# Two adaptive-norm layers: Mamba with experts, then linear attention with experts

A Trainium2 kernel in raw Bass, and a series of changes to it. Each change is traced through the code, then its result is given.

The kernel runs 16 batches through two layers in consecutive blocks; each block gives the sync, scalar, GPSIMD, tensor and vector engines their own instruction streams. Each sweep is a two-stage software pipeline: `step(a, b)` interleaves, slot by slot, the first half of one batch with the second half of the batch before it, and a `Fori` loop covers the middle batches. Within a block, order between engines comes from semaphores: a `Signal` turns a batch and a count into the threshold `batch * self.per + n`, and a `Chain` orders dependent vector instructions. Some PSUM banks are shared through rings, where each use names the signal and count that free its bank for a later use. Intermediate results pass between the two sweeps through internal DRAM tensors.

## The inputs

The reference program's inputs, by name, type and shape:

~~~text
L0_attn_x: float32 [16, 512, 128]
L0_attn_in_proj_w: float32 [128, 512]
L0_attn_conv_w: float32 [4, 1, 256]
L0_attn_conv_b: float32 [256]
L0_attn_x_proj_w: float32 [256, 48]
L0_attn_dt_proj_w: float32 [16, 256]
L0_attn_dt_proj_b: float32 [256]
L0_attn_A_log: float32 [256, 16]
L0_attn_D: float32 [256]
L0_attn_out_proj_w: float32 [256, 128]
L0_ffn_gate_w: float32 [8, 128]
L0_ffn_w1: float32 [8, 128, 512]
L0_ffn_b1: float32 [8, 512]
L0_ffn_w2: float32 [8, 512, 128]
L0_ffn_b2: float32 [8, 128]
L0_c: float32 [16, 128]
L0_wmod: float32 [128, 768]
L1_attn_Wq: float32 [128, 16, 64]
L1_attn_Wk: float32 [128, 16, 64]
L1_attn_Wv: float32 [128, 16, 64]
L1_attn_Wo: float32 [16, 64, 128]
L1_attn_proj: float32 [64, 64]
L1_attn_W1: float32 [128, 512]
L1_attn_b1: float32 [512]
L1_attn_W2: float32 [512, 128]
L1_attn_b2: float32 [128]
L1_attn_ln1_g: float32 [128]
L1_attn_ln1_b: float32 [128]
L1_attn_ln2_g: float32 [128]
L1_attn_ln2_b: float32 [128]
L1_ffn_gate_w: float32 [16, 128]
L1_ffn_w1: float32 [16, 64, 128]
L1_ffn_w2: float32 [16, 128, 64]
L1_ffn_sfc1: float32 [256, 128]
L1_ffn_sfc2: float32 [256, 128]
L1_ffn_sfc3: float32 [128, 256]
L1_c: float32 [16, 128]
L1_wmod: float32 [128, 768]
~~~

## The kernel

This version passes the check below. Parts that the changes do not touch are left out, as marked.

~~~python
from contextlib import ExitStack
import concourse.bass as bass
from concourse import mybir
F32 = mybir.dt.float32
BF16 = mybir.dt.bfloat16
U32 = mybir.dt.uint32
ALU = mybir.AluOpType
ACT = mybir.ActivationFunctionType
AX = mybir.AxisListType
RMAX = bass.bass_isa.ReduceOp.max
P = 128
NB, T, D = 16, 512, 128
J = T // P
DI = 256
G = DI // P
NS = 16
RK = DI // 16
TAPS = 4
PAD = TAPS - 1
E0, FF = 8, 512
FC = FF // P
H, DH = 16, 64
HD = H * DH
PR = HD // P
VW = P + 1
E1, HE = 16, 64
MC = E1 * HE // P
SC = 256 // P
EPS_MOD = 1e-5
EPS_ENC = 1e-6
EPS_FEAT = 1e-6
DN = float(DH) ** -0.25
DIAG = DN * DN / 2.0
BIG = 3.0e38
def columns(parts):
    at, where = 0, {}
    for name, n in parts:
        where[name] = (at, n)
        at += n
    return where, at
KEEP, KEEP_N = columns([("ident", P), ("iota", E1), ("wv", HD)])
ONCE, ONCE_N = columns([("wmod0", 6 * D), ("wmod1", 6 * D), ("c0", NB), ("c1", NB),
                        ("wkT", HD), ("wqT", HD), ("proj", P)])
ONE, ONE_N = columns([("inw", 2 * DI), ("convw", G * TAPS), ("convb", G), ("xw", G * P), ("dtw", DI),
                      ("dtb", G), ("alog", G * NS), ("dskip", G), ("outw", G * D), ("gate", E0),
                      ("w1", E0 * FF), ("b1", E0 * FC), ("w2", E0 * FF), ("b2", J * D), ("wk", HD)])
TWO, TWO_N = columns([("wq", HD), ("wo", HD), ("w1", FF), ("b1", FC), ("w2", FF), ("b2", T),
# ... lines 48 to 50 left out
    def __init__(self, sem, per):
        self.sem, self.per = sem, per
    def __call__(self, batch, n):
        return self.sem, batch * self.per + n
class Chain:
    def __init__(self, eng, signal):
        self.eng, self.signal, self.n, self.batch = eng, signal, 0, None
    def begin(self, batch):
        assert self.n in (0, self.signal.per), (self.n, self.signal.per)
        self.n, self.batch = 0, batch
    def step(self, ins):
        self.n += 1
        ins.then_inc(self.signal.sem, 1)
        self.eng.wait_ge(*self.signal(self.batch, self.n))
class Norm:
    def __init__(self, sb, sig, name, eps):
# ... lines 67 to 72 left out
        self.sums, self.stats, self.veps, self.rstd, self.xhat, self.turned, self.out = (
            sig(name + "_" + n, 1) for n in ("sums", "stats", "veps", "rstd", "xhat", "turned", "out"))
def hold(eng, passed):
    eng.sem_inc(passed, 1)
def norm_dve(dve, ln, src, it, passed):
    dve.wait_ge(*ln.xhat(it, 0))
    for j in range(J):
# ... lines 80 to 90 left out
    last.then_inc(ln.xhat.sem, 1)
def norm_pool(pool, ln, half, it, passed):
    pool.wait_ge(*ln.stats(it, 1))
    hold(pool, passed)
    pool.tensor_scalar(ln.ve[:, :], ln.mv[:, :, 1], ln.eps, None, ALU.add).then_inc(ln.veps.sem, 1)
    pool.wait_ge(*ln.veps(it, 1))
    pool.tensor_tensor(ln.rs[:, :], ln.ve[:, :], half[:, 0:J], ALU.pow).then_inc(ln.rstd.sem, 1)
def norm_pe(pe, ln, ps, ident, it):
    pe.wait_ge(*ln.xhat(it, 1))
    for j in range(J):
        last = pe.transpose(ps[:, j * P:(j + 1) * P], ln.xh[:, j, :], ident)
    last.then_inc(ln.turned.sem, 1)
def mid(ap, n):
    return ap.unsqueeze(1).to_broadcast([ap.shape[0], n, ap.shape[1]])
def inner(ap, m):
    return ap.unsqueeze(2).to_broadcast([ap.shape[0], ap.shape[1], m])
def adaln_depth2(nc, x, keep, once, one, two, pick16, out):
    ctx = ExitStack()
    with ctx:
        held = []
        def sem(name):
            held.append(nc.alloc_semaphore(name=name))
            return held[-1]
        def end_part():
            nc.clear_and_free_semaphores(held)
            held.clear()
            nc.all_engine_barrier()
        def sig(name, per):
            return Signal(sem(name), per)
        def sbuf(stack):
            def sb(name, shape, dt=F32):
                return stack.enter_context(nc.sbuf_tensor(name, shape, dt))
            return sb
        x_v = x.rearrange("b (j p) d -> b p j d", p=P)
        out_v = out.rearrange("b (j p) d -> b p j d", p=P)
        gate_rows = nc.dram_tensor("gate_rows", (4, NB, D), F32, kind="Internal").ap()
        x2_dram = nc.dram_tensor("x2_dram", (NB, P, J * D), F32, kind="Internal").ap()
        h3_dram = nc.dram_tensor("h3_dram", (NB, P, T), F32, kind="Internal").ap()
        kv_dram = nc.dram_tensor("kv_dram", (NB, P, PR * VW + 1), F32, kind="Internal").ap()
# ... lines 130 to 139 left out
        banks = [ctx.enter_context(nc.psum_tensor(f"bank{n}", [P, T], F32)) for n in range(8)]
        with ExitStack() as part:
            sb = sbuf(part)
            once_sb = sb("once_sb", [P, ONCE_N])
            def W(name, a=0, b=None):
                at, n = ONCE[name]
                return once_sb[:, at + a:at + (n if b is None else b)]
# ... lines 147 to 153 left out
            with nc.Block() as block:
                @block.sync
                def _(sp):
                    sp.dma_start(once_sb[:, :], once).then_inc(w_in, 16)
                    sp.dma_start(keep_sb[:, :], keep).then_inc(w_in, 16)
                    sp.wait_ge(gr_ready, 1)
                    sp.dma_start(gate_rows.rearrange("r b d -> b r d"),
                                 gr[:, :].rearrange("b (r d) -> b r d", r=4)).then_inc(gr_out, 16)
                    sp.wait_ge(gr_out, 16)
                @block.gpsimd
                def _(pool):
                    pool.memset(ones[:, :], 1.0)
                    pool.memset(half[:, :], -0.5)
                    pool.memset(mxrun[:, :], -BIG)
                @block.scalar
                def _(act):
                    act.wait_ge(w_in, 32)
                    act.activation(sc[:, :], W("c0", 0, 2 * NB), ACT.Silu).then_inc(c_ready, 1)
                    for n, dst in enumerate((pk, pk, pq, pq)):
                        act.wait_ge(fold, n + 1)
                        o = (n % 2) * T
                        act.activation(dst[:, o:o + T], banks[n][:, :], ACT.Copy, scale=DN).then_inc(done_s, 1)
                @block.tensor
                def _(pe):
# ... lines 178 to 217 left out
        with ExitStack() as part:
            sb = sbuf(part)
            one_sb = sb("one_sb", [P, ONE_N])
            def V1(name):
                at, n = ONE[name]
                return one_sb[:, at:at + n]
# ... lines 224 to 243 left out
            S = sb("S", [P, T], BF16)
            R = sb("R", [P, T])
# ... lines 246 to 280 left out
            V = sb("V", [P, J, PR, VW])
# ... lines 282 to 294 left out
            (logits, lshift, lexp, gw, gturn, gT_ok, b2ps, facc0, up, hid_ok, down, prod_ok, fadd, x2m, x2_ok,
             kps, dps, vps, sq_ok, ssum, ush, vc, bmx_ok, call, ncb_ok, mxr, kvc, kf, kv, kvs_ok, chainB) = (
                sig(n, p) for n, p in (
                    ("logits", 1), ("lshift", 1), ("lexp", 1), ("gw", 1), ("gturn", 1), ("gT_ok", 1), ("b2ps", 1),
                    ("facc0", 1), ("up", E0 * FC), ("hid_ok", E0 * FC), ("down", E0), ("prod_ok", E0), ("fadd", E0),
                    ("x2m", 1), ("x2_ok", 1), ("kps", 2 * J), ("dps", 2 * J), ("vps", 2 * J), ("sq_ok", 2 * J),
                    ("ssum", 2 * J), ("ush", 2 * J), ("vc", 2 * J), ("bmx_ok", 1), ("call", 1), ("ncb_ok", 1),
                    ("mxr", 1), ("kvc", 1), ("kf", J), ("kv", 1), ("kvs_ok", 3), ("chainB", 5 + 2 * J)))
            ring = [("turn2", L2.out, 1), ("logits", lshift, 1), ("up0", hid_ok, 1), ("up1", hid_ok, 2),
                    ("gates", gT_ok, 1)]
            ring += [(f"up{n}", hid_ok, n + 1) for n in range(2, E0 * FC)]
            ring += [("turn3", L3.out, 1)]
            for m in range(2 * J):
                ring += [(f"k{m}", sq_ok, m + 1), (f"d{m}", ush, m + 1), (f"v{m}", vc, m + 1)]
            RN = 3
            assert len(ring) % RN == 0
            use = {name: n for n, (name, _, _) in enumerate(ring)}
            def ring1(name):
                return banks[2 + use[name] % RN]
            def ring1_free(pe, name, b):
                n = use[name] - RN
                if n >= 0:
                    pe.wait_ge(*ring[n][1](b, ring[n][2]))
                else:
                    pe.wait_ge(*ring[n][1](b, 0))
            SLOTS = 4 + NS + 1
            HALVES = {1: (0,), 2: (1, 2), 3: (3, 4)}
            HALVES.update({s: (s + 1,) for s in range(4, 15)})
            PROD_SLOT = {}
            for s, hs in HALVES.items():
                for q in hs:
                    if q % 2:
                        PROD_SLOT[s + 1] = q // 2
            def sweep(eng, step):
                step(0, None)
                step(1, 0)
                with eng.Fori(2, NB) as i:
                    step(i, i - 1)
                step(None, NB - 1)
            with nc.Block() as block:
                @block.sync
                def _(sp):
                    sp.dma_start(one_sb[:, :], one).then_inc(w_in, 16)
                    sp.dma_start(pick_sb[:, :, :], pick16).then_inc(w_in, 16)
                    def step(a, b):
                        if a is not None:
                            sp.wait_ge(*x1_ok(a, 0))
                            sp.dma_start(xs[:, :, :], x_v[a]).then_inc(x_in.sem, 16)
                            sp.dma_start(ga[:, :], gate_rows[0, a].partition_broadcast(P)).then_inc(ga_in.sem, 16)
                        if b is not None:
                            sp.wait_ge(*x2_ok(b, 0))
                            sp.dma_start(gb[:, :], gate_rows[1, b].partition_broadcast(P)).then_inc(gb_in.sem, 16)
                            sp.wait_ge(*x2_ok(b, 1))
                            sp.dma_start(x2_dram[b], x2[:, :, :].rearrange("p j d -> p (j d)"))\
                              .then_inc(x2_out.sem, 16)
                            sp.wait_ge(*L3.out(b, 1))
                            sp.dma_start(h3_dram[b], hT3[:, :]).then_inc(h3_out.sem, 16)
                    sweep(sp, step)
                    sp.wait_ge(*x2_out(NB, 0))
                    sp.wait_ge(*h3_out(NB, 0))
                    sp.wait_ge(*kv_out(NB, 0))
                @block.scalar
                def _(act):
# ... lines 358 to 361 left out
                    def mamba(slot, a):
                        if slot == 0:
                            act.wait_ge(*L1.turned(a, 1))
                            act.wait_ge(*in_done(a, 0))
                            act.activation(hT[:, :], banks[0][:, :], ACT.Identity, scale=modc[:, 0, a, 1:2],
                                           bias=modc[:, 0, a, 0:1]).then_inc(L1.out.sem, 1)
                        elif slot == 1:
                            for g in range(G):
                                act.wait_ge(*in_done(a, g + 1))
                                act.wait_ge(*conv(a, 0))
                                act.activation(xpad[:, g, PAD:], banks[g][:, :], ACT.Copy).then_inc(xraw.sem, 1)
                            for g in range(G):
                                act.wait_ge(*in_done(a, G + g + 1))
                                act.wait_ge(*yz_ok(a, 0))
                                act.activation(zs[:, g, :], banks[g][:, :], ACT.Silu).then_inc(zsilu.sem, 1)
                            act.wait_ge(*conv(a, G))
                            act.wait_ge(*acc0(a, 0))
                            act.wait_ge(*dtx_ok(a, 0))
                            act.activation(xc[:, :, :], cv[:, :, :], ACT.Silu).then_inc(xc_ok.sem, 1)
                        elif slot == 2:
                            act.wait_ge(*xdbl(a, 1))
                            act.wait_ge(*dtps(a, 0))
                            act.activation(dtr[96:96 + RK, :], banks[0][96:96 + RK, :], ACT.Copy)\
                               .then_inc(dtr_ok.sem, 1)
                            act.wait_ge(*cbc(a, 0))
                            act.activation(S[0:96, :], banks[0][0:96, :], ACT.Copy).then_inc(s_hi.sem, 1)
                            act.wait_ge(*s_rem(a, 1))
                            act.activation(Rb[64:96, :], R[64:96, :], ACT.Copy).then_inc(s_remb.sem, 1)
                        elif slot == 3:
                            for g in range(G):
                                act.wait_ge(*dtps(a, g + 1))
                                act.wait_ge(*xc_ok(a, 1))
                                act.activation(ax[:, g, :], banks[1 - g][:, :], ACT.Abs, bias=dtb[:, g:g + 1])\
                                   .then_inc(dtabs.sem, 1)
                            act.wait_ge(*dtabs(a, G))
                            act.activation(ax[:, :, :], ax[:, :, :], ACT.Exp, scale=-1.0).then_inc(dtexp.sem, 1)
                            act.wait_ge(*dtexp(a, 1))
                            act.activation(ax[:, :, :], ax[:, :, :], ACT.Ln, bias=1.0).then_inc(dtln.sem, 1)
                            act.wait_ge(*yz_ok(a, 0))
                            for g in range(G):
                                last = act.activation(acc[:, g, :], xc[:, g, :], ACT.Copy, scale=dskip[:, g:g + 1])
                            last.then_inc(acc0.sem, 1)
                        elif slot < 4 + NS:
                            n = slot - 4
                            if n == 0:
                                act.wait_ge(*dt_ok(a, 1))
                            act.wait_ge(*scan(a, G * (n - 1) if n >= 2 else 0))
                            for g in range(G):
                                act.activation(dec[:, n % 2, g, :], dt[:, g, :], ACT.Exp,
                                               scale=aneg[:, g, n:n + 1]).then_inc(dec_ok.sem, 1)
                    def relus(b, first, last):
                        for n in range(first, last):
                            e, f = divmod(n, FC)
                            act.wait_ge(*up(b, n + 1))
                            act.wait_ge(*down(b, e - 1 if e >= 2 else 0))
                            act.activation(hid[:, e % 2, f, :], banks[2 + use[f"up{n}"] % RN][:, :], ACT.Relu,
                                           bias=b1c[:, n:n + 1]).then_inc(hid_ok.sem, 1)
                    def key_tile(b, m):
# ... lines 420 to 425 left out
                        act.activation(V[:, j, 4 * s:4 * s + 4, 0:P],
                                       ring1(f"v{m}")[:, :].rearrange("p (r d) -> p r d", r=4),
                                       ACT.Copy).then_inc(vc.sem, 1)
                    def experts(slot, b):
                        if slot == 0:
# ... lines 431 to 438 left out
                        elif slot == 2:
                            act.wait_ge(*gturn(b, 1))
                            act.wait_ge(*b2ps(b, 0))
                            act.activation(gT[:, :], ring1("gates")[:, 0:P], ACT.Copy).then_inc(gT_ok.sem, 1)
                            relus(b, 2, 6)
                        elif slot == 3:
# ... lines 445 to 456 left out
                        if slot == SLOTS - 1:
# ... lines 458 to 463 left out
                            for n, (first, count) in enumerate(((0, 3), (3, 3), (6, 2))):
                                act.activation(kvs[:, first * VW:(first + count) * VW],
                                               banks[5 + n][:, 0:count * VW], ACT.Copy).then_inc(kvs_ok.sem, 1)
                            act.wait_ge(*kvs_ok(b, 3))
                            act.wait_ge(*kvc(b, 1))
                            act.dma_start(kv_dram[b], kvs[:, :]).then_inc(kv_out.sem, 16)
                    def step(a, b):
                        for slot in range(SLOTS):
                            if a is not None:
                                mamba(slot, a)
                            if b is not None:
                                experts(slot, b)
                    sweep(act, step)
                @block.gpsimd
                def _(pool):
                    pool.memset(xpad[:, :, 0:PAD], 0.0).then_inc(init, 1)
                    pool.memset(V[:, :, :, P:VW], 1.0).then_inc(init, 1)
                    pool.memset(gp[:, :, :], 0.0).then_inc(init, 1)
                    pool.memset(x1[:, :, :], 0.0).then_inc(init, 1)
                    def mamba(slot, a):
                        if slot == 0:
                            norm_pool(pool, L1, half, a, passed)
                        elif 4 <= slot < 4 + NS:
                            n = slot - 4
                            if n == 0:
                                pool.wait_ge(*acc0(a, 1))
                            pool.wait_ge(*z_ok(a, n + 1))
                            pool.wait_ge(*accum(a, n))
                            pool.tensor_tensor(acc[:, :, :], acc[:, :, :], zz[:, n % 2, :, :], ALU.add)\
                                .then_inc(accum.sem, 1)
                    def add_expert(b, e):
                        pool.wait_ge(*prod_ok(b, e + 1))
                        if e == 0:
                            pool.wait_ge(*facc0(b, 1))
                        pool.wait_ge(*fadd(b, e))
                        pool.tensor_tensor(facc[:, :, :], facc[:, :, :], prod[:, e % 2, :, :], ALU.add)\
                            .then_inc(fadd.sem, 1)
                    def experts(slot, b):
                        if slot == 0:
                            norm_pool(pool, L2, half, b, passed)
                        elif 3 <= slot <= 15 and slot in PROD_SLOT:
                            add_expert(b, PROD_SLOT[slot])
# ... lines 506 to 514 left out
                        elif slot == 16:
                            norm_pool(pool, L3, half, b, passed)
                        elif slot == SLOTS - 1:
                            pool.wait_ge(*bmx_ok(b, 1))
                            pool.wait_ge(*kf(b, 0))
                            pool.wait_ge(*kvc(b, 0))
                            hold(pool, passed)
                            pool.partition_all_reduce(cb[:, :], bmx[:, :], P, RMAX).then_inc(call.sem, 1)
                            pool.wait_ge(*call(b, 1))
# ... lines 524 to 532 left out
                    def step(a, b):
                        for slot in range(SLOTS):
                            if a is not None:
                                mamba(slot, a)
                            if b is not None:
                                experts(slot, b)
                    sweep(pool, step)
                @block.tensor
                def _(pe):
                    pe.wait_ge(w_in, 32)
                    def mamba(slot, a):
                        if slot == 0:
                            pe.wait_ge(*u_ok(a, 0))
                            norm_pe(pe, L1, banks[0], ident, a)
                        elif slot == 1:
                            pe.wait_ge(*L1.out(a, 1))
                            for c in range(2 * G):
                                if c == 1:
                                    pe.wait_ge(*ao_ok(a, 0))
                                elif c >= G:
                                    pe.wait_ge(*xraw(a, c - G + 1))
                                pe.matmul(banks[c % 2][:, :], inw[:, c * P:(c + 1) * P], hT[:, :],
                                          start=True, stop=True).then_inc(in_done.sem, 1)
                        elif slot == 2:
                            pe.wait_ge(*xc_ok(a, 1))
                            pe.wait_ge(*zsilu(a, 1))
                            for g in range(G):
                                last = pe.matmul(banks[0][:, :], xw[:, g, :], xc[:, g, :],
                                                 start=(g == 0), stop=(g == G - 1))
                            last.then_inc(xdbl.sem, 1)
                        elif slot == 3:
                            pe.wait_ge(*dtr_ok(a, 1))
                            for g in range(G):
                                if g == 0:
                                    pe.wait_ge(*zsilu(a, 2))
                                else:
                                    pe.wait_ge(*s_hi(a, 1))
                                    pe.wait_ge(*s_rem(a, 1))
                                pe.matmul(banks[1 - g][:, :], dtw[96:96 + RK, g * P:(g + 1) * P],
                                          dtr[96:96 + RK, :], start=True, stop=True).then_inc(dtps.sem, 1)
                    def spread(a, n, which):
                        if n == 0:
                            pe.wait_ge(*s_mid(a, 1))
                            pe.wait_ge(*s_lo(a, 1))
                            pe.wait_ge(*dtmax(a, 2 - which))
                        else:
# ... lines 579 to 581 left out
                    def mamba_out(a):
                        pe.wait_ge(*yz_ok(a, 1))
                        pe.wait_ge(*z_ok(a, NS))
                        for j in range(J):
                            for g in range(G):
                                last = pe.matmul(banks[1][:, j * D:(j + 1) * D], yz[:, g, j * P:(j + 1) * P],
                                                 outw[:, g, :], start=(g == 0), stop=(g == G - 1))
                        last.then_inc(oproj.sem, 1)
                    def ups(b, q):
                        for n in range(2 * q, 2 * q + 2):
                            e, f = divmod(n, FC)
                            ring1_free(pe, f"up{n}", b)
                            pe.matmul(ring1(f"up{n}")[:, :], w1[:, e, f * P:(f + 1) * P], hT2[:, :],
                                      start=True, stop=True).then_inc(up.sem, 1)
                    def downs(b, e):
                        pe.wait_ge(*hid_ok(b, FC * (e + 1)))
                        if e < 2:
                            pe.wait_ge(*kvs_ok(b, 0))
# ... lines 600 to 607 left out
                    def key_tile(b, m):
                        j, s = divmod(m, 2)
                        for name, w, done in (("k", wk, kps), ("d", pk[:, :], dps), ("v", wv, vps)):
                            ring1_free(pe, f"{name}{m}", b)
                            pe.matmul(ring1(f"{name}{m}")[:, :], hT3[:, j * P:(j + 1) * P],
                                      w[:, s * T:(s + 1) * T], start=True, stop=True).then_inc(done.sem, 1)
# ... lines 614 to 657 left out
                    def step(a, b):
                        for slot in range(SLOTS):
                            n = slot - 4
                            if a is not None:
                                mamba(slot, a)
                                if 0 <= n < NS:
                                    spread(a, n, 0)
                                    spread(a, n, 1)
                                if n == NS:
                                    mamba_out(a)
                            if b is not None:
                                experts(slot, b)
                    sweep(pe, step)
                @block.vector
                def _(dve):
# ... lines 673 to 676 left out
                    def mamba(slot, a):
                        if slot == 0:
                            dve.wait_ge(*x_in(a, 16))
                            norm_dve(dve, L1, xs, a, passed)
                        elif slot == 1:
                            dve.wait_ge(*xc_ok(a, 0))
                            dve.wait_ge(*dt_ok(a, 0))
                            for g in range(G):
                                dve.wait_ge(*xraw(a, g + 1))
                                cA.step(dve.tensor_scalar(cv[:, g, :], xpad[:, g, PAD:], convw[:, g, PAD:],
                                                          convb[:, g:g + 1], ALU.mult, ALU.add))
                                for k in range(PAD):
                                    ins = dve.scalar_tensor_tensor(cv[:, g, :], xpad[:, g, k:k + T],
                                                                   convw[:, g, k:k + 1], cv[:, g, :],
                                                                   ALU.mult, ALU.add)
                                    if k < PAD - 1:
                                        cA.step(ins)
                                    else:
                                        ins.then_inc(conv.sem, 1)
                        elif slot == 2:
                            dve.wait_ge(*s_hi(a, 1))
                            dve.tensor_tensor(S[32:64, :], banks[0][32:64, :], S[32:64, :], ALU.subtract)\
                               .then_inc(s_mid.sem, 1)
                            dve.wait_ge(*s_lo(a, 0))
                            dve.tensor_tensor(R[64:96, :], banks[0][64:96, :], S[64:96, :], ALU.subtract)\
                               .then_inc(s_rem.sem, 1)
                            dve.wait_ge(*s_remb(a, 1))
                            dve.tensor_tensor(S[64:96, :], R[64:96, :], Rb[64:96, :], ALU.subtract)\
                               .then_inc(s_lo.sem, 1)
                        elif slot == 3:
                            dve.wait_ge(*dec_ok(a, 0))
                            for g in range(G):
                                dve.wait_ge(*dtabs(a, g + 1))
                                dve.tensor_scalar(dt[:, g, :], banks[1 - g][:, :], dtb[:, g:g + 1], 0.0,
                                                  ALU.add, ALU.max).then_inc(dtmax.sem, 1)
                            dve.wait_ge(*dtln(a, 1))
                            dve.wait_ge(*dtmax(a, G))
                            dve.tensor_tensor(dt[:, :, :], dt[:, :, :], ax[:, :, :], ALU.add).then_inc(dt_ok.sem, 1)
                            dve.wait_ge(*dt_ok(a, 1))
                            dve.tensor_tensor(dtx[:, :, :], dt[:, :, :], xc[:, :, :], ALU.mult)\
                               .then_inc(dtx_ok.sem, 1)
                            dve.wait_ge(*dtx_ok(a, 1))
                            dve.wait_ge(*oproj(a, 0))
                        elif slot < 4 + NS:
                            n = slot - 4
                            dve.wait_ge(*bb(a, n + 1))
                            dve.tensor_tensor(u[:, :, :], dtx[:, :, :], mid(banks[0][:, :], G), ALU.mult)\
# ... lines 724 to 759 left out
                    def experts(slot, b):
# ... lines 761 to 763 left out
                        elif slot == 1:
# ... lines 765 to 778 left out
                            dve.tensor_tensor(lm[:, :, :], lg, m8[:, :, 0:1].to_broadcast([P, J, E0]),
                                              ALU.subtract).then_inc(lshift.sem, 1)
                            dve.wait_ge(*lexp(b, 1))
                            cB.step(dve.tensor_reduce(esum[:, :], ex[:, :, :], AX.X, ALU.add))
# ... lines 783 to 809 left out
                    def step(a, b):
                        cA.begin(a)
                        cB.begin(b)
                        for slot in range(SLOTS):
                            if a is not None:
                                mamba(slot, a)
                            if b is not None:
                                experts(slot, b)
# ... lines 818 to 821 left out
def sweep_two(nc, ctx, sem, sig, sbuf, banks, ident, iota, wv, pq, modc, ones, half, mxrun, nmx, two,
              gate_rows, x2_dram, h3_dram, kv_dram, out_v):
    with ExitStack() as part:
        sb = sbuf(part)
        two_sb = sb("two_sb", [P, TWO_N])
        def V2(name):
            at, n = TWO[name]
            return two_sb[:, at:at + n]
# ... lines 830 to 874 left out
        disp = sb("disp", [P, J, E1])
        dT = sb("dT", [E1, T])
        NX = MC + SC
        th = sb("th", [P, 2, T])
# ... lines 879 to 881 left out
        ob = sb("ob", [P, J, D])
        w_in, init, nmx_ok, passed = (sem(n) for n in ("w2_in", "init2", "nmx_ok", "passed2"))
        h3_in, kv_in, x2_in, gab_in, res_out = (sig(n, 16) for n in ("h3_in", "kv_in", "x2_in", "gab_in", "res_out"))
        gab_in.per = 32
        L5, L6, L7 = (Norm(sb, sig, n, e) for n, e in (("n5", EPS_ENC), ("n6", EPS_ENC), ("n7", EPS_MOD)))
        M = 2 * J
        (sf, hsb, vsps, evs_ok, kvb_ok, qps, qd, qsq, qss, qu, qe, qt, qT_ok, num, rd_ok, at_ok, att, aT_ok,
         wo_ok, chainC) = (sig(n, p) for n, p in (
             ("sf", 1), ("hsb", 1), ("vsps", 2), ("evs_ok", 2), ("kvb_ok", 1), ("qps", M), ("qd", M), ("qsq", M),
             ("qss", M), ("qu", M), ("qe", M), ("qt", M), ("qT_ok", M), ("num", M), ("rd_ok", M), ("at_ok", M),
             ("att", M), ("aT_ok", M), ("wo_ok", M), ("chainC", 1 + 2 * M)))
        (w1ps, vb_ok, ee_ok, em_ok, he, w2ps, gg_ok, t6a, t6b, x3_ok, lg_ok, gidx, gd_ok, gex_ok, disp_ok, dtp, dT_ok,
         xps, yps, th_ok, sl_ok, hm_ok, mo, fin, ob_ok, chainD) = (sig(n, p) for n, p in (
             ("w1ps", FC), ("vb_ok", FC), ("ee_ok", FC), ("em_ok", FC), ("he", FC), ("w2ps", 1), ("gg_ok", 1), ("t6a", 1),
             ("t6b", 1), ("x3_ok", 1), ("lg_ok", 1), ("gidx", 1), ("gd_ok", 1), ("gex_ok", 1), ("disp_ok", 1),
             ("dtp", 1), ("dT_ok", 1), ("xps", NX), ("yps", NX), ("th_ok", NX), ("sl_ok", NX), ("hm_ok", NX),
             ("mo", 1), ("fin", 1), ("ob_ok", 1), ("chainD", 8)))
        ringC = [("vs0", evs_ok, 1), ("vs1", evs_ok, 2)]
        for t in range(M + 2):
            if t < M:
                ringC += [(f"q{t}", qsq, t + 1), (f"d{t}", qu, t + 1)]
            if 1 <= t <= M:
                ringC += [(f"t{t - 1}", qT_ok, t), (f"n{t - 1}", at_ok, t)]
            if t >= 2:
                ringC += [(f"a{t - 2}", aT_ok, t - 1)]
        ringC += [("turn5", L5.out, 1)]
        ringD = [(f"w{f}", vb_ok, f + 1) for f in range(FC)] + [("turn7", L7.out, 1), ("lg", gidx, 1), ("dT", dT_ok, 1)]
        for q in range(NX):
            ringD += [(f"x{q}", sl_ok, q + 1), (f"y{q}", hm_ok, q + 1)]
        def make_ring(uses, first, size):
            place = {name: n for n, (name, _, _) in enumerate(uses)}
            def bank(name):
                return banks[first + place[name] % size]
            def free(pe, name, b):
                n = place[name]
                if n >= size:
                    _, done, count = uses[n - size]
                    pe.wait_ge(*done(b, count))
                else:
                    back = max(k for k in range(len(uses)) if k % size == n % size)
                    _, done, _ = uses[back]
                    pe.wait_ge(*done(b, 0))
            return bank, free
        bankC, freeC = make_ring(ringC, 0, 3)
        bankD, freeD = make_ring(ringD, 5, 2)
        SLOTS = M + 3
        def sweep(eng, step):
            step(0, None)
            step(1, 0)
            with eng.Fori(2, NB) as i:
                step(i, i - 1)
            step(None, NB - 1)
        def steps(attend, feed, begin=None):
            def step(c, d):
                if begin:
                    begin(c, d)
                for slot in range(SLOTS):
                    if c is not None:
                        attend(slot, c)
                    if d is not None:
                        feed(slot, d)
            return step
        XQ = {5: (0, 1), 6: (2, 3), 7: (4, 5), 8: (6, 7), 9: (8, 9)}
        with nc.Block() as block:
            @block.sync
            def _(sp):
                sp.dma_start(two_sb[:, :], two).then_inc(w_in, 16)
                def step(c, d):
                    if c is not None:
                        sp.wait_ge(*wo_ok(c, 0))
                        sp.dma_start(h3[:, :], h3_dram[c]).then_inc(h3_in.sem, 16)
                        sp.wait_ge(*kvb_ok(c, 0))
                        sp.dma_start(kvl[:, :], kv_dram[c]).then_inc(kv_in.sem, 16)
                    if d is not None:
                        sp.wait_ge(*x3_ok(d, 0))
                        sp.dma_start(x2[:, :, :].rearrange("p j d -> p (j d)"), x2_dram[d]).then_inc(x2_in.sem, 16)
                        sp.wait_ge(*fin(d, 0))
                        for k in range(2):
                            sp.dma_start(gab[:, k, :], gate_rows[2 + k, d].partition_broadcast(P))\
                              .then_inc(gab_in.sem, 16)
                        sp.wait_ge(*ob_ok(d, 1))
                        sp.dma_start(out_v[d], ob[:, :, :]).then_inc(res_out.sem, 16)
                sweep(sp, step)
                sp.wait_ge(*res_out(NB, 0))
            @block.scalar
            def _(act):
                act.wait_ge(w_in, 16)
                act.wait_ge(nmx_ok, 1)
                def attend(slot, c):
# ... lines 971 to 992 left out
                    if 0 <= m < M:
                        act.wait_ge(*att(c, m + 1))
                        act.wait_ge(*wo_ok(c, m - 1 if m >= 2 else 0))
                        act.activation(aT[:, m % 2, :], bankC(f"a{m}")[:, :], ACT.Copy).then_inc(aT_ok.sem, 1)
                    if slot == SLOTS - 1:
                        act.wait_ge(*L5.turned(c, 1))
# ... lines 999 to 1001 left out
                def feed(slot, d):
                    if slot < 2:
                        for f in (2 * slot, 2 * slot + 1):
                            act.wait_ge(*w1ps(d, f + 1))
                            act.wait_ge(*he(d, f - 1 if f >= 2 else 0))
                            act.activation(vb[:, f % 2, :], bankD(f"w{f}")[:, :], ACT.Identity,
                                           bias=b1c[:, f:f + 1]).then_inc(vb_ok.sem, 1)
                            act.wait_ge(*em_ok(d, f + 1))
                            act.activation(ee[:, f % 2, :], ee[:, f % 2, :], ACT.Exp).then_inc(ee_ok.sem, 1)
                    elif slot == 4:
                        act.wait_ge(*L7.turned(d, 1))
                        act.wait_ge(*xps(d, 0))
                        act.wait_ge(*yps(d, 0))
                        act.activation(hT4[:, :], bankD("turn7")[:, :], ACT.Identity, scale=modc[:, 1, d, 3:4],
                                       bias=modc[:, 1, d, 2:3]).then_inc(L7.out.sem, 1)
                        act.wait_ge(*gd_ok(d, 1))
                        act.activation(gex[:, :], gd[:, :], ACT.Exp).then_inc(gex_ok.sem, 1)
                        act.wait_ge(*dtp(d, 1))
                        act.activation(dT[:, :], bankD("dT")[0:E1, :], ACT.Copy).then_inc(dT_ok.sem, 1)
                    for q in XQ.get(slot, ()):
                        act.wait_ge(*xps(d, q + 1))
# ... lines 1023 to 1027 left out
            def _(pool):
# ... lines 1029 to 1032 left out
                def attend(slot, c):
                    if slot == SLOTS - 1:
                        norm_pool(pool, L5, half, c, passed)
                def feed(slot, d):
                    if slot == 3:
# ... lines 1038 to 1049 left out
                        pool.wait_ge(*ob_ok(d, 0))
                        pool.wait_ge(*L7.xhat(d, 0))
                        pool.tensor_tensor(x3[:, :, :], x2[:, :, :], t6[:, :, :], ALU.add).then_inc(x3_ok.sem, 1)
                    elif slot == 4:
# ... lines 1054 to 1060 left out
            def _(pe):
# ... lines 1062 to 1118 left out
                def feed(slot, d):
# ... lines 1120 to 1126 left out
                    elif slot == 2:
# ... lines 1128 to 1130 left out
                        for j in range(J):
                            pe.matmul(banks[7][:, j * D:(j + 1) * D], o1T[:, j * P:(j + 1) * P], ident,
                                      start=False, stop=False, skip_group_check=True)
                        pe.wait_ge(*he(d, FC))
                        for j in range(J):
                            for f in range(FC):
# ... lines 1137 to 1140 left out
                    elif slot == 4:
                        freeD(pe, "turn7", d)
                        norm_pe(pe, L7, bankD("turn7"), ident, d)
                        freeD(pe, "lg", d)
                        pe.wait_ge(*L7.out(d, 1))
                        for j in range(J):
                            last = pe.matmul(bankD("lg")[:, j * E1:(j + 1) * E1], hT4[:, j * P:(j + 1) * P], gatew,
# ... lines 1148 to 1154 left out
                    for q in XQ.get(slot, ()):
                        if q < SC:
                            lx, ly, rhs = s1w[:, q * P:(q + 1) * P], s2w[:, q * P:(q + 1) * P], hT4[:, :]
                        else:
                            r = q - SC
                            lx, ly, rhs = mw1[:, r * P:(r + 1) * P], pick[0:E1, r, :], dT[:, :]
                            pe.wait_ge(*dT_ok(d, 1))
                        freeD(pe, f"x{q}", d)
                        pe.matmul(bankD(f"x{q}")[:, :], lx, hT4[:, :], start=True, stop=True).then_inc(xps.sem, 1)
# ... lines 1164 to 1176 left out
            def _(dve):
# ... lines 1178 to 1226 left out
                def feed(slot, d):
                    if slot < 2:
                        if slot == 0:
                            dve.wait_ge(*w2ps(d, 0))
                        for f in (2 * slot, 2 * slot + 1):
                            dve.wait_ge(*vb_ok(d, f + 1))
                            dve.wait_ge(*he(d, f - 1 if f >= 2 else 0))
                            dve.tensor_scalar(ee[:, f % 2, :], vb[:, f % 2, :], 0.0, None, ALU.min)\
                               .then_inc(em_ok.sem, 1)
                            dve.wait_ge(*ee_ok(d, f + 1))
                            dve.scalar_tensor_tensor(hE[:, f, :], ee[:, f % 2, :], -1.0, vb[:, f % 2, :],
                                                     ALU.add, ALU.max).then_inc(he.sem, 1)
                    elif slot == 3:
                        dve.wait_ge(*w2ps(d, 1))
                        dve.wait_ge(*t6a(d, 0))
                        norm_dve(dve, L6, banks[7][:, :].rearrange("p (j d) -> p j d", j=J), d, passed)
                    elif slot == 4:
                        dve.wait_ge(*x3_ok(d, 1))
                        dve.wait_ge(*L7.turned(d, 0))
                        norm_dve(dve, L7, x3, d, passed)
                        lg = bankD("lg")[:, 0:J * E1].rearrange("p (j e) -> p j e", j=J)
# ... lines 1248 to 1253 left out
                        for j in range(J):
                            last = dve.max_index(idx[:, j, :], m8[:, j, :], lg[:, j, :])
                        last.then_inc(gidx.sem, 1)
                        dve.wait_ge(*gidx(d, 1))
                        dve.wait_ge(*gex_ok(d, 0))
                        dve.tensor_tensor(gd[:, :], m8[:, :, 1], m8[:, :, 0], ALU.subtract).then_inc(gd_ok.sem, 1)
                        for k, oh in enumerate((oh1, oh2)):
                            cD.step(dve.tensor_tensor(oh[:, :, :], mid(iota[:, 0:E1], J),
# ... lines 1262 to 1286 left out
                def begin(c, d):
                    cC.begin(c)
                    cD.begin(d)
                sweep(dve, steps(attend, feed, begin))
def kernel(**inputs):
# ... lines 1292 to 1295 left out
    A = {k: np.asarray(v) for k, v in inputs.items()}
    def pack(where, width, parts):
        w = np.zeros((P, width), np.float32)
        for name, (first, n) in where.items():
            a = parts[name]
            r, a = a if isinstance(a, tuple) else (0, a)
            a = a.reshape(a.shape[0], -1)
            w[r:r + a.shape[0], first:first + a.shape[1]] = a
        return w
    def chunks(a, n):
        return a.reshape(n, P, -1).transpose(1, 0, 2)
    def blocks(a, n):
        w = np.zeros((n * a.shape[0], n * a.shape[1]), np.float32)
        for k in range(n):
            w[k * a.shape[0]:(k + 1) * a.shape[0], k * a.shape[1]:(k + 1) * a.shape[1]] = a
        return w
    ident = np.eye(P, dtype=np.float32)
    iota = np.tile(np.arange(E1, dtype=np.float32), (P, 1))
# ... lines 1314 to 1339 left out
    two = pack(TWO, TWO_N, {
        "wq": A["L1_attn_Wq"], "wo": chunks(A["L1_attn_Wo"].reshape(HD, D), PR), "w1": A["L1_attn_W1"],
        "b1": A["L1_attn_b1"].reshape(FC, P).T, "w2": chunks(A["L1_attn_W2"], FC),
        "b2": np.tile(A["L1_attn_b2"], J)[None], "g1": A["L1_attn_ln1_g"][:, None],
        "be1": A["L1_attn_ln1_b"][:, None], "g2": np.tile(A["L1_attn_ln2_g"], (P, 1)),
        "be2": np.tile(A["L1_attn_ln2_b"], (P, 1)), "gate": A["L1_ffn_gate_w"].T,
# ... lines 1346 to 1353 left out
    args = [nc.dram_tensor(f"in_{n}", a.shape, mybir.dt.from_np(a.dtype), kind="ExternalInput").ap()
            for n, a in arrays.items()]
    out = nc.dram_tensor("out_0", (NB, T, D), F32, kind="ExternalOutput").ap()
# ... lines 1357 to 1360 left out
~~~

## The check

Each version is built for the chip and then run in the instruction-level simulator with its race detector on. The run must end, and the outputs must be finite and agree with the reference within bounds. A version can fail by a data race (a PSUM bank conflict among them), a semaphore race, a deadlock, NaN or inf, wrong values, a read of memory that it has not written, or a refusal by the build. The simulator fills memory that was never written with NaN and refuses most reads of bytes that still belong to an earlier tile.

## Change 1, to the kernel above

~~~diff
--- before.py
+++ after.py
@@ -905,7 +905,7 @@
             if t >= 2:
                 ringC += [(f"a{t - 2}", aT_ok, t - 1)]
         ringC += [("turn5", L5.out, 1)]
-        ringD = [(f"w{f}", vb_ok, f + 1) for f in range(FC)] + [("turn7", L7.out, 1), ("lg", gidx, 1), ("dT", dT_ok, 1)]
+        ringD = [(f"w{f}", he, f + 1) for f in range(FC)] + [("turn7", L7.out, 1), ("lg", gidx, 1), ("dT", dT_ok, 1)]
         for q in range(NX):
             ringD += [(f"x{q}", sl_ok, q + 1), (f"y{q}", hm_ok, q + 1)]
         def make_ring(uses, first, size):
~~~

In `ringD`, the four `w{f}` entries now give `he` at count `f + 1` as the signal that frees their bank, where they gave `vb_ok` at the same count. Two things are to be checked: whether `he` can reach each awaited count without any matmul that the tensor engine issues after that wait, and whether `he` at `f + 1` implies that the read of `bankD(f"w{f}")` has finished.

`make_ring(ringD, 5, 2)` makes the use at place n, from n = 2 on, wait on the entry at n - 2. The changed entries are places 0 to 3, so w2 awaits `he(d, 1)`, w3 `he(d, 2)`, turn7 `he(d, 3)` and lg `he(d, 4)`, which are 4d + 1 to 4d + 4 because `he` has `per` FC = 4. The vector engine raises `he` to f + 1 after `vb_ok(d, f + 1)`, `ee_ok(d, f + 1)` and, for f >= 2, `he(d, f - 1)`. The scalar engine raises those two after `w1ps(d, f + 1)`, `em_ok(d, f + 1)` and the same earlier `he`. The latest matmul of this ring in that chain is the one into w{f}, two places before the waiting use. The vector engine's slot-0 `feed` is no new dependency either: before the change w3's `vb_ok(d, 2)` already followed `em_ok(d, 1)`, which is raised there. By slot 4, where turn7 and lg wait, `pe.wait_ge(*he(d, FC))` has already passed in slot 2.

The bank is read by the `ACT.Identity` activation into `vb[:, f % 2, :]`, which itself increments `vb_ok`. The vector engine passes `dve.wait_ge(*vb_ok(d, f + 1))` before it issues the instruction that increments `he`. Count f + 1 therefore follows the end of the read.

Verdict: it passes the check.

Result: the version passed the check.

## Change 2, to the kernel above

~~~diff
--- before.py
+++ after.py
@@ -327,8 +327,7 @@
                         PROD_SLOT[s + 1] = q // 2
             def sweep(eng, step):
                 step(0, None)
-                step(1, 0)
-                with eng.Fori(2, NB) as i:
+                with eng.Fori(1, NB) as i:
                     step(i, i - 1)
                 step(None, NB - 1)
             with nc.Block() as block:
~~~

The first part's `sweep` drops the separately emitted `step(1, 0)` and starts its `Fori` at 1, so that the loop body also runs batches 1 and 0. Two things are to be checked: whether each wait in `step(i, i - 1)` has the right threshold on the trip where `b` is 0, and whether `cA.begin` and `cB.begin` find a permitted count at every trace of `step`.

`Signal.__call__` returns `batch * self.per + n`, and the first trip has i = 1, so a is 1 and b is 0. `up` has `per` 32: the scalar engine awaits 1 to 32 on that trip and 33 to 64 on the next. `fadd(b, e)` asks for 0 to 7. In `ring1_free`, turn2, logits and up0 index the last three entries, k7, d7 and v7, and await `sq_ok`, `ush` and `vc` at `(b, 0)`: 0 when b is 0, and 8 when b is 1. On the other side `x1_ok(1, 0)` asks for batch 0, which `step(0, None)` ran. The trips cover (1, 0) to (15, 14), and `step(None, NB - 1)` ends batch 15; the five engines share this `sweep`.

`step` is traced three times, since the `with` body is traced once. `cA.begin` finds 0, then the `per` left by the mamba trace, then `per` again. `cB.begin` finds 0, then 0 because no experts ran with b None, then 5 + 2 * J = 13, its `per`. Each satisfies the assert.

Verdict: it passes the check.

Result: the version passed the check.

## Change 3, on top of change 1

~~~diff
--- before.py
+++ after.py
@@ -385,8 +385,6 @@
                                .then_inc(dtr_ok.sem, 1)
                             act.wait_ge(*cbc(a, 0))
                             act.activation(S[0:96, :], banks[0][0:96, :], ACT.Copy).then_inc(s_hi.sem, 1)
-                            act.wait_ge(*s_rem(a, 1))
-                            act.activation(Rb[64:96, :], R[64:96, :], ACT.Copy).then_inc(s_remb.sem, 1)
                         elif slot == 3:
                             for g in range(G):
                                 act.wait_ge(*dtps(a, g + 1))
@@ -483,6 +481,13 @@
                     def mamba(slot, a):
                         if slot == 0:
                             norm_pool(pool, L1, half, a, passed)
+                        elif slot == 2:
+                            pool.wait_ge(*s_rem(a, 1))
+                            hold(pool, passed)
+                            pool.tensor_copy(Rb[64:96, :], R[64:96, :]).then_inc(s_remb.sem, 1)
+                            pool.wait_ge(*s_remb(a, 1))
+                            pool.tensor_tensor(S[64:96, :], R[64:96, :], Rb[64:96, :], ALU.subtract)\
+                                .then_inc(s_lo.sem, 1)
                         elif 4 <= slot < 4 + NS:
                             n = slot - 4
                             if n == 0:
@@ -700,9 +705,6 @@
                             dve.wait_ge(*s_lo(a, 0))
                             dve.tensor_tensor(R[64:96, :], banks[0][64:96, :], S[64:96, :], ALU.subtract)\
                                .then_inc(s_rem.sem, 1)
-                            dve.wait_ge(*s_remb(a, 1))
-                            dve.tensor_tensor(S[64:96, :], R[64:96, :], Rb[64:96, :], ALU.subtract)\
-                               .then_inc(s_lo.sem, 1)
                         elif slot == 3:
                             dve.wait_ge(*dec_ok(a, 0))
                             for g in range(G):
@@ -927,8 +929,7 @@
         SLOTS = M + 3
         def sweep(eng, step):
             step(0, None)
-            step(1, 0)
-            with eng.Fori(2, NB) as i:
+            with eng.Fori(1, NB) as i:
                 step(i, i - 1)
             step(None, NB - 1)
         def steps(attend, feed, begin=None):
~~~

The `Rb` copy and the `S[64:96, :]` subtraction move from the scalar and vector engines to `pool` slot 2, and the `sweep` in `sweep_two` starts its `Fori` at 1. Two things are to be checked: whether `s_rem`, `s_remb` and `s_lo` still order all accesses to `R`, `Rb` and `S` without a cyclic wait, and whether the waits in `sweep_two` hold for `d` equal to 0 inside the loop.

`R[64:96, :]` is written by the vector engine after `s_lo(a, 0)`. Pool waits for `s_rem(a, 1)`, copies into `Rb`, waits for `s_remb(a, 1)` and subtracts into `S[64:96, :]`, raising `s_lo`, which `spread` awaits in slot 4. Each wait points to earlier work, so data order holds without a cycle. In `sweep_two`, `batch * self.per + n` is correct for d = 0 too.

What follows the subtraction on Pool decides. HALVES[2] holds q = 1, so `PROD_SLOT[3]` is 0, and in `step(1, 0)` slot 3 calls `add_expert(0, 0)`. It awaits `prod_ok` at 1, `facc0` at 1 and `fadd` at 0; none of these is `s_lo`, whose new count, in the printed lines, is first awaited by `spread` in slot 4.

The Trainium skill's GPSIMD page says consecutive Pool instructions are no barrier between Q7 cores. It gives core k partitions 16k to 16k + 15 of every instruction. Counted from an instruction's start, core 0 serves partitions 64 to 79 on `[64:96]`, while on the 128-partition `facc` add core 4 does. Core 4 can read them while core 0 still reads `R` and `Rb`. Such overlapping reads are a race, and on trn2 they can corrupt data or hang the engine.

Verdict: it fails with a data race.

Result: the version failed with a data race.

~~~text
RaceCondition: Serialization hazard (Pool instruction with Q7 core 0 reading SBUF partitions 64-79 then Pool instruction with Q7 core 4 reading SBUF partitions 64-79): the earlier instruction is Pool instruction #38 and engine Pool is only synchronized with Pool instructions through #37 when the current instruction issues; two Q7 cores both reading, or both writing, the same 16 SBUF partitions at the same time can corrupt data and hang the Pool engine (seen on trn2 hardware). Make the Pool engine wait for the earlier instruction's completion before it issues the current one.
Earlier instruction:
I-1257 :  PL TensorTensor wait:S[s_remb]>=2 out=[dt.bfloat16@S_set+32768:[[512, 32], [1, 512]]] in=[dt.float32@R_set+32768:[[512, 32], [1, 512]], dt.bfloat16@Rb_set+32768:[[512, 32], [1, 512]]] op=AluOpType.subtract  update:S[s_lo]++1
[cut]
~~~

## Change 4, on top of change 2

~~~diff
--- before.py
+++ after.py
@@ -904,7 +904,7 @@
             if t >= 2:
                 ringC += [(f"a{t - 2}", aT_ok, t - 1)]
         ringC += [("turn5", L5.out, 1)]
-        ringD = [(f"w{f}", vb_ok, f + 1) for f in range(FC)] + [("turn7", L7.out, 1), ("lg", gidx, 1), ("dT", dT_ok, 1)]
+        ringD = [(f"w{f}", he, f + 1) for f in range(FC)] + [("turn7", L7.out, 1), ("lg", gidx, 1), ("dT", dT_ok, 1)]
         for q in range(NX):
             ringD += [(f"x{q}", sl_ok, q + 1), (f"y{q}", hm_ok, q + 1)]
         def make_ring(uses, first, size):
@@ -926,8 +926,7 @@
         SLOTS = M + 3
         def sweep(eng, step):
             step(0, None)
-            step(1, 0)
-            with eng.Fori(2, NB) as i:
+            with eng.Fori(1, NB) as i:
                 step(i, i - 1)
             step(None, NB - 1)
         def steps(attend, feed, begin=None):
~~~

In `sweep_two`, the `w{f}` entries of `ringD` are freed by `he` instead of `vb_ok`, and `sweep` runs `step(1, 0)` as the first trip of its `Fori`. Two things are to be checked: whether `he` can reach each count `freeD` awaits without later tensor-engine work, and whether every wait in the loop body has the right threshold on the trip where `d` is 0.

Places 0 to 3 of `ringD` are w0 to w3 on two banks, so w2, w3, turn7 and lg await `he` at 4d + 1, 4d + 2, 4d + 3 and 4d + 4. Count f + 1 is raised by the vector engine's `scalar_tensor_tensor`, after `vb_ok`, `ee_ok` and at most `he(d, f - 1)`. The scalar engine's share needs `w1ps(d, f + 1)`, the matmul into w{f} itself, two places earlier in the ring. No later matmul of the ring enters the chain, and the vector engine's slot-0 `feed` is no new dependency: w3's former `vb_ok(d, 2)` already followed `em_ok(d, 1)`, which is raised there. The read of the bank precedes `vb_ok`, hence also `he`.

The first trip has c = 1 and d = 0. `freeD` for w0 and w1 takes the last entries of matching parity among 27, y9 and x9, so it awaits `hm_ok(0, 0)` and `sl_ok(0, 0)`, both 0; on the next trip both are NX = 10. The `he` thresholds are 1 to 4. `x3_ok(0, 0)` and `fin(0, 0)` are 0. Fifteen trips store d = 0 to 14 and `step(None, NB - 1)` stores 15: 16 stores of 16 give 256, exactly `res_out(NB, 0)`.

Verdict: it passes the check.

Result: the version passed the check.

## Change 5, on top of change 4

~~~diff
--- before.py
+++ after.py
@@ -904,7 +904,7 @@
             if t >= 2:
                 ringC += [(f"a{t - 2}", aT_ok, t - 1)]
         ringC += [("turn5", L5.out, 1)]
-        ringD = [(f"w{f}", he, f + 1) for f in range(FC)] + [("turn7", L7.out, 1), ("lg", gidx, 1), ("dT", dT_ok, 1)]
+        ringD = [(f"w{f}", vb_ok, f + 1) for f in range(FC)] + [("turn7", L7.out, 1), ("lg", gidx, 1), ("dT", dT_ok, 1)]
         for q in range(NX):
             ringD += [(f"x{q}", sl_ok, q + 1), (f"y{q}", hm_ok, q + 1)]
         def make_ring(uses, first, size):
~~~

The `w{f}` entries of `ringD` go back from `he` to `vb_ok` as the signal that frees their bank, while both `Fori` loops still start at 1. Two things are to be checked: whether `vb_ok` at `f + 1` implies that the last read of `bankD(f"w{f}")` has finished, and whether the halves of `vb` and `ee` stay protected by the remaining waits on `he`.

`vb_ok` is incremented by the activation that reads `bankD(f"w{f}")` with `ACT.Identity` and writes `vb[:, f % 2, :]`. The Trainium skill's PSUM page says an increment attached to an engine instruction fires on its completion. The steps after it, `ALU.min`, `ACT.Exp` and the `scalar_tensor_tensor`, read only `vb` and `ee`. With two banks, w2, w3, turn7 and lg await `vb_ok` at 4d + 1 to 4d + 4, so each overwrite follows the activation's end.

The halves are indexed by `f % 2`, so f reuses what f - 2 used. Their last reader is the `scalar_tensor_tensor` of f - 2, which takes both `ee` and `vb` and brings `he` to f - 1. Both the scalar engine before writing `vb` and the vector engine before writing `ee` await `he(d, f - 1 if f >= 2 else 0)`. For f = 2 and 3 these are counts 1 and 2 of the batch; for f = 0 and 1 the threshold is 4d, all four uses of every earlier batch and 0 at d = 0. A tensor engine that runs ahead changes neither half.

Verdict: it passes the check.

Result: the version passed the check.
